# A change to a kernel

A Trainium2 kernel in raw Bass. Each change is traced through the code before it is run; then its result is given, and at the end why.

## The inputs

The reference program's inputs, by name, type and shape:

~~~text
x: float32 [32, 64, 128]
ctx_1024: float32 [32, 64, 128]
L0_xattn_Wq: float32 [128, 128]
L0_xattn_bq: float32 [128]
L0_xattn_Wk: float32 [128, 128]
L0_xattn_bk: float32 [128]
L0_xattn_Wv: float32 [128, 128]
L0_xattn_bv: float32 [128]
L0_xattn_Wo: float32 [128, 128]
L0_xattn_bo: float32 [128]
L0_ffn_router_w: float32 [8, 128]
L0_ffn_router_b: float32 [8]
L0_ffn_w1: float32 [8, 512, 128]
L0_ffn_b1: float32 [8, 512]
L0_ffn_w2: float32 [8, 128, 512]
L0_ffn_b2: float32 [8, 128]
L0_ffn_ln_w: float32 [128]
L0_ffn_ln_b: float32 [128]
~~~

## The kernel

This version passes the check below.

~~~python
from contextlib import ExitStack
import concourse.bass as bass
from concourse import mybir
ALU = mybir.AluOpType
ACT = mybir.ActivationFunctionType
AX = mybir.AxisListType
F32 = mybir.dt.float32
F16 = mybir.dt.float16
BF16 = mybir.dt.bfloat16
P = 128
D = 128
HEADS = 16
HD = D // HEADS
BATCH, SEQ = 32, 64
TOKENS = BATCH * SEQ
PAIRS = TOKENS // P
SLOTS = 3
STAGES = 4
EXPERTS = 8
FF = 512
FC = FF // P
BLOCKS = TOKENS // 512
BT = 512 // P
EPS_OUT = 1e-12
WARM = 10
CHUNK = 4
SCALE = float(HD) ** -0.5
EPS_IN = 1e-5
def attention(nc, x1, w_hi, w_lo, x, ctxT, w4, consts, bo, w_ffn):
    with ExitStack() as stack:
        def sb(name, shape, dt=F32):
            return stack.enter_context(nc.sbuf_tensor(name, shape, dt))
        def pb(name, shape, dt=F32):
            return stack.enter_context(nc.psum_tensor(name, shape, dt))
        def sem(name):
            return stack.enter_context(nc.semaphore(name))
        x_sb = sb("x_sb", [P, PAIRS, D])
        x_res = sb("x_res", [P, PAIRS, D])
        w_raw = sb("w_raw", [P, 2 * EXPERTS, 512])
        ctx_sb = [sb(f"ctx{i}", [P, P]) for i in range(SLOTS)]
        w = sb("w", [P, 4, D])
        cst = sb("cst", [P, P + 11])
        id32, mh, mm, b_col = cst[:, 0:P], cst[:, P:P + 4], cst[:, P + 4:P + 8], cst[:, P + 8:P + 11]
        bq_s = sb("bq_s", [P, 1])
        bo_row = sb("bo_row", [P, D])
        bv_mat = sb("bv_mat", [P, P])
        bvo = sb("bvo", [P, D])
        id16 = sb("id16", [P, P], F16)
        sel = sb("sel", [P, 4, 4, 96], F16)
        stats = sb("stats", [P, PAIRS, 6])
        mv = sb("mv", [P, PAIRS, 2])
        half = sb("half", [P, PAIRS])
        veps = sb("veps", [P, PAIRS])
        rstd = sb("rstd", [P, PAIRS])
        nmr = sb("nmr", [P, PAIRS])
        nmean = sb("nmean", [P, PAIRS])
        xh = [sb(f"xh{i}", [P, D]) for i in range(SLOTS)]
        xr = [sb(f"xr{i}", [P, D]) for i in range(SLOTS)]
        cols = [sb(f"cols{i}", [P, 2, P]) for i in range(SLOTS)]
        qk = [sb(f"qk{i}", [P, 2, P]) for i in range(SLOTS)]
        qk_hi = [sb(f"qk_hi{i}", [P, 2, P], F16) for i in range(SLOTS)]
        qk_lo = [sb(f"qk_lo{i}", [P, 2, P], F16) for i in range(SLOTS)]
        kbd = [sb(f"kbd{i}", [P, 4, P], F16) for i in range(SLOTS)]
        q_stack = [sb(f"q_stack{i}", [P, 4, P], F16) for i in range(SLOTS)]
        k_stack = [sb(f"k_stack{i}", [P, 4, P], F16) for i in range(SLOTS)]
        qbd = [sb(f"qbd{i}", [P, 4, 4, P], F16) for i in range(SLOTS)]
        vbd = [sb(f"vbd{i}", [P, 2, 8, 17]) for i in range(SLOTS)]
        nmax = [sb(f"nmax{i}", [P, 4, 32], F16) for i in range(SLOTS)]
        pT = [sb(f"pT{i}", [P, 4, 256]) for i in range(SLOTS)]
        rden = [sb(f"rden{i}", [P, 8, 2]) for i in range(SLOTS)]
        att = [sb(f"att{i}", [P, 8, 2, HD]) for i in range(SLOTS)]
        psS = pb("psS", [P, 2, 512])
        psT = pb("psT", [P, 2, 512])
        psR = [pb("psRq", [P, 4, P]), pb("psRk", [P, 4, P])]
        psA = pb("psA", [P, 512])
        psV = pb("psV", [P, 512])
        act_warm = sb("act_warm", [P, 1])
        warm = sb("warm", [P, 512], BF16)
        warm_ready = sem("warm_ready")
        x_in = [sem(f"x_in{c}") for c in range(PAIRS // CHUNK)]
        wraw_in = [sem(f"wraw_in{i}") for i in range(4)]
        hi_split = sem("hi_split")
        lo_split = sem("lo_split")
        ctx_in = sem("ctx_in")
        w_in = sem("w_in")
        c_in = sem("c_in")
        const_ready = sem("const_ready")
        pool_const = sem("pool_const")
        stats_raw = sem("stats_raw")
        stats_ready = sem("stats_ready")
        rs = sem("rs")
        bvo_ps = sem("bvo_ps")
        bvo_sb = sem("bvo_sb")
        res_ready = sem("res_ready")
        xh_ready = sem("xh_ready")
        xr_ready = sem("xr_ready")
        colsT = sem("colsT")
        cols_sb = sem("cols_sb")
        qkv_ps = sem("qkv_ps")
        qkv_sb = sem("qkv_sb")
        bd_ready = sem("bd_ready")
        s_ps = sem("s_ps")
        max_ready = sem("max_ready")
        mT_ps = sem("mT_ps")
        rep_ps = sem("rep_ps")
        rep_sb = sem("rep_sb")
        mT_sb = sem("mT_sb")
        qbd_ready = sem("qbd_ready")
        hi_ready = sem("hi_ready")
        t_ps = sem("t_ps")
        exp_ready = sem("exp_ready")
        pv_ps = sem("pv_ps")
        rden_ready = sem("rden_ready")
        att_ready = sem("att_ready")
        out_done = sem("out_done")
        x_t = x.rearrange("(t p) d -> p t d", p=P)
        block = stack.enter_context(nc.Block())
        def steps(engine, step):
            for v in range(STAGES):
                step(v, v)
            with engine.Fori(0, (PAIRS - STAGES) // SLOTS) as i:
                for k in range(SLOTS):
                    step(i * SLOTS + (STAGES + k), STAGES + k, True)
            for v in range(PAIRS, PAIRS + STAGES):
                step(v, v)
        def runs(v0, lag, steady):
            return steady or 0 <= v0 - lag < PAIRS
        @block.sync
        def _(sp):
            sp.dma_start(x_sb[:, 0:CHUNK, :], x_t[:, 0:CHUNK, :]).then_inc(x_in[0], 16)
            sp.dma_start(w[:], w4).then_inc(w_in, 16)
            sp.dma_start(ctx_sb[0][:], ctxT[:, 0:P]).then_inc(ctx_in, 16)
            for c in range(1, PAIRS // CHUNK):
                sp.dma_start(x_sb[:, c * CHUNK:(c + 1) * CHUNK, :],
                             x_t[:, c * CHUNK:(c + 1) * CHUNK, :]).then_inc(x_in[c], 16)
            for v in range(1, PAIRS):
                sp.wait_ge(ctx_in, 16 * v)
                if v >= SLOTS:
                    sp.wait_ge(qkv_ps, v - SLOTS + 1)
                sp.dma_start(ctx_sb[v % SLOTS][:], ctxT[:, v * P:(v + 1) * P]).then_inc(ctx_in, 16)
                if v == 2:
                    for i in range(4):
                        sp.dma_start(w_raw[:, 4 * i:4 * i + 4, :], w_ffn[:, 4 * i:4 * i + 4, :]).then_inc(wraw_in[i], 16)
        @block.gpsimd
        def _(pool):
            g = nc.gpsimd
            g.memset(half[:], -0.5).then_inc(pool_const, 1)
            for i in range(SLOTS):
                g.memset(vbd[i][:], 0.0).then_inc(pool_const, 1)
                g.memset(nmax[i][:], 0.0).then_inc(pool_const, 1)
            pool.wait_ge(pool_const, 1 + 2 * SLOTS)
            for i in range(SLOTS):
                g.memset(k_stack[i][96:P], 1.0).then_inc(pool_const, 1)
            pool.wait_ge(pool_const, 1 + 3 * SLOTS)
            for i in range(SLOTS):
                for b in range(2):
                    g.memset(vbd[i][64 * b:64 * b + 64, b, :, 16:17], 1.0).then_inc(pool_const, 1)
            pool.wait_ge(pool_const, 1 + 5 * SLOTS)
            def rstd_of(c):
                t = slice(c * CHUNK, (c + 1) * CHUNK)
                pool.wait_ge(stats_ready, (c + 1) * CHUNK)
                g.tensor_scalar(veps[:, t], mv[:, t, 1], EPS_IN, 1.0, ALU.add, ALU.mult).then_inc(rs, 1)
                g.tensor_scalar(nmean[:, t], mv[:, t, 0], -1.0, 1.0, ALU.mult, ALU.mult).then_inc(rs, 1)
                pool.wait_ge(rs, 4 * c + 2)
                g.tensor_tensor(rstd[:, t], veps[:, t], half[:, t], ALU.pow).then_inc(rs, 1)
                pool.wait_ge(rs, 4 * c + 3)
                g.tensor_tensor(nmr[:, t], nmean[:, t], rstd[:, t], ALU.mult).then_inc(rs, 1)
                pool.wait_ge(rs, 4 * c + 4)
            def normalise(v, s, reused):
                at = bass.ds(v, 1)
                g.tensor_tensor(xr[s][:], x_sb[:, at, :].rearrange("p a d -> p (a d)"),
                                rstd[:, at].to_broadcast([P, D]), ALU.mult).then_inc(xr_ready, 1)
                if reused:
                    pool.wait_ge(colsT, v - (SLOTS - 1))
                    pool.nop()
                pool.wait_ge(xr_ready, v + 1)
                pool.nop()
                g.tensor_tensor(xh[s][:], xr[s][:], nmr[:, at].to_broadcast([P, D]), ALU.add).then_inc(xh_ready, 1)
            def residual(v):
                at = bass.ds(v, 1)
                g.tensor_tensor(x_res[:, at, :].rearrange("p a d -> p (a d)"),
                                x_sb[:, at, :].rearrange("p a d -> p (a d)"), bvo[:], ALU.add).then_inc(res_ready, 1)
            def low_part(v):
                at = bass.ds(v, 1)
                pool.wait_ge(hi_split, v + 1)
                pool.nop()
                g.tensor_tensor(w_lo[:, at, :].rearrange("p a d -> p (a d)"),
                                w_raw[:, at, :].rearrange("p a d -> p (a d)"),
                                w_hi[:, at, :].rearrange("p a d -> p (a d)"), ALU.subtract).then_inc(lo_split, 1)
            rstd_of(0)
            for v in range(SLOTS):
                normalise(v, v, False)
            for c in range(1, PAIRS // CHUNK):
                rstd_of(c)
            normalise(SLOTS, 0, True)
            pool.wait_ge(bvo_sb, 1)
            with pool.Fori(0, (PAIRS - STAGES) // SLOTS) as i:
                for k in range(SLOTS):
                    residual(i * SLOTS + k)
                    normalise(i * SLOTS + (STAGES + k), (STAGES + k) % SLOTS, True)
                    low_part(i * SLOTS + k)
            for v in range(PAIRS - STAGES, PAIRS):
                residual(v)
                low_part(v)
        @block.vector
        def _(dve):
            v_ = nc.vector
            v_.memset(warm[:], 0.0).then_inc(warm_ready, 1)
            def chunk_stats(c):
                dve.wait_ge(x_in[c], 16)
                for t in range(c * CHUNK, (c + 1) * CHUNK):
                    v_.bn_stats(stats[:, t, :], x_sb[:, t, :]).then_inc(stats_raw, 1)
                for t in range(c * CHUNK, (c + 1) * CHUNK):
                    dve.wait_ge(stats_raw, t + 1)
                    v_.bn_aggr(mv[:, t, :], stats[:, t, :]).then_inc(stats_ready, 1)
            chunk_stats(0)
            dve.wait_ge(c_in, 32)
            v_.tensor_copy(id16[:], id32).then_inc(const_ready, 1)
            v_.memset(sel[:], 0.0).then_inc(const_ready, 1)
            v_.memset(bv_mat[:], 1.0).then_inc(const_ready, 1)
            v_.tensor_scalar(bq_s[:], b_col[:, 0:1], SCALE, None, ALU.mult).then_inc(const_ready, 1)
            dve.wait_ge(const_ready, 4)
            for i, blocks in enumerate(((0, 2), (1,), (0, 1), (2,))):
                for k in blocks:
                    v_.tensor_copy(sel[:, i, :, 32 * k:32 * k + 32],
                                   id16[:].rearrange("p (g c) -> p g c", g=4)).then_inc(const_ready, 1)
            v_.tensor_scalar(bv_mat[:], bv_mat[:], b_col[:, 2:3], None, ALU.mult).then_inc(const_ready, 1)
            dve.wait_ge(bvo_ps, 1)
            v_.tensor_tensor(bvo[:], psV[:, 0:D], bo_row[:], ALU.add).then_inc(bvo_sb, 1)
            for c in range(1, PAIRS // CHUNK):
                chunk_stats(c)
            def step(v, v0, steady=False):
                s = v0 % SLOTS
                s1, s2, s3 = (v0 - 1) % SLOTS, (v0 - 2) % SLOTS, (v0 - 3) % SLOTS
                def largest(h):
                    dve.wait_ge(s_ps, 2 * v - 1 + h)
                    v_.tensor_reduce(nmax[s1][:, 2 * h:2 * h + 2, 0:4],
                                     psS[:, :, 0:256].rearrange("p g (h k) -> p g h k", h=4),
                                     AX.X, ALU.max, negate=True).then_inc(max_ready, 1)
                if runs(v0, 1, steady):
                    largest(0)
                if runs(v0, 2, steady):
                    dve.wait_ge(mT_sb, v - 1)
                    for j in range(4):
                        last = v_.tensor_scalar(qbd[s2][:, :, j, :], q_stack[s2][:], mm[:, j:j + 1], None, ALU.mult)
                    last.then_inc(qbd_ready, 1)
                if runs(v0, 3, steady) or runs(v0, 4, steady):
                    dve.wait_ge(pv_ps, v - 2)
                if runs(v0, 3, steady):
                    pv = psV[:, P:P + 272].rearrange("p (h b c) -> p h b c", h=8, b=2)
                    v_.reciprocal(rden[s3][:], pv[:, :, :, 16]).then_inc(rden_ready, 1)
                if runs(v0, 4, steady):
                    dve.wait_ge(res_ready, v - 3)
                    t = bass.ds(v - 4, 1)
                    v_.tensor_tensor(x1[:, t, :].rearrange("p a d -> p (a d)"), psV[:, 0:D],
                                     x_res[:, t, :].rearrange("p a d -> p (a d)"), ALU.add).then_inc(out_done, 1)
                if runs(v0, 3, steady):
                    dve.wait_ge(rden_ready, v - 2)
                    for h2 in range(2):
                        r = slice(64 * h2, 64 * h2 + 64)
                        for b in range(2):
                            last = v_.tensor_tensor(att[s3][64 * b:64 * b + 64, :, h2, :],
                                                    pv[r, :, b, 8 * h2:8 * h2 + 8],
                                                    rden[s3][r, :, b:b + 1].to_broadcast([64, 8, 8]), ALU.mult)
                    last.then_inc(att_ready, 1)
                if runs(v0, 0, steady):
                    dve.wait_ge(qkv_sb, v + 1)
                    v_.tensor_copy(qk_hi[s][:], qk[s][:]).then_inc(hi_ready, 1)
                    dve.wait_ge(hi_ready, v + 1)
                    v_.tensor_tensor(qk_lo[s][:], qk[s][:], qk_hi[s][:], ALU.subtract)
                    for j in range(4):
                        last = v_.tensor_scalar(kbd[s][:, j, :], qk_hi[s][:, 1, :], mh[:, j:j + 1], None, ALU.mult)
                    last.then_inc(bd_ready, 1)
                if runs(v0, 1, steady):
                    largest(1)
            dve.wait_ge(pool_const, 1 + 5 * SLOTS)
            steps(dve, step)
        @block.scalar
        def _(act):
            a = nc.scalar
            a.dma_start(cst[:], consts).then_inc(c_in, 16)
            a.dma_start(bo_row[:], bo.to_broadcast([P, D])).then_inc(c_in, 16)
            act.wait_ge(pool_const, 1)
            a.activation(act_warm[:], half[:, 0:1], ACT.Exp)
            act.wait_ge(c_in, 32)
            act.wait_ge(const_ready, 11)
            act.wait_ge(pool_const, 1 + 5 * SLOTS)
            for i in range(4):
                act.wait_ge(wraw_in[i], 16)
            def step(v, v0, steady=False):
                s, s1, s2 = v0 % SLOTS, (v0 - 1) % SLOTS, (v0 - 2) % SLOTS
                first, last = runs(v0, 0, steady), runs(v0, 4, steady)
                if first or last:
                    act.wait_ge(colsT, v + 1)
                    c0, c1 = (0 if first else 1), (2 if last else 1)
                    a.copy(cols[s][:, c0:c1, :], psA[:, c0 * P:c1 * P]).then_inc(cols_sb, 1)
                if runs(v0, 1, steady):
                    act.wait_ge(rep_ps, v)
                    a.copy(q_stack[s1][0:96], psR[0][0:96])
                    a.copy(k_stack[s1][0:96], psR[1][0:96]).then_inc(rep_sb, 1)
                if runs(v0, 2, steady):
                    act.wait_ge(mT_ps, v - 1)
                    a.copy(q_stack[s2][96:P], psR[0][96:P].rearrange("p g q -> p (g q)")[:, 0:256].bitcast(F16)
                           .rearrange("p (g q) -> p g q", g=4)).then_inc(mT_sb, 1)
                if first:
                    act.wait_ge(qkv_ps, v + 1)
                    a.activation(qk[s][:, 1, :], psA[:, P:2 * P], ACT.Identity, bias=b_col[:, 1:2])
                    a.activation(qk[s][:, 0, :], psA[:, 0:P], ACT.Identity, bias=bq_s[:, 0:1], scale=SCALE)
                    for b in range(2):
                        r = slice(64 * b, 64 * b + 64)
                        ins = a.copy(vbd[s][r, b, :, 0:16],
                                     psA[r, 2 * P:3 * P].rearrange("p (h c) -> p h c", h=8))
                    ins.then_inc(qkv_sb, 1)
                if runs(v0, 2, steady):
                    act.wait_ge(t_ps, v - 1)
                    a.activation(pT[s2][:].rearrange("p g q -> p (g q)"), psT[:].rearrange("p a q -> p (a q)"),
                                 ACT.Exp).then_inc(exp_ready, 1)
                if runs(v0, 3, steady):
                    at = bass.ds(v - 3, 1)
                    a.copy(w_hi[:, at, :].rearrange("p a d -> p (a d)"),
                           w_raw[:, at, :].rearrange("p a d -> p (a d)")).then_inc(hi_split, 1)
            steps(act, step)
        @block.tensor
        def _(pe):
            t_ = nc.tensor
            pe.wait_ge(warm_ready, 1)
            for _ in range(WARM):
                t_.matmul(psS[:, 0, :], warm[:, 0:P], warm[:], start=True, stop=True)
            pe.wait_ge(w_in, 16)
            pe.wait_ge(const_ready, 11)
            t_.matmul(psV[:, 0:D], bv_mat[:], w[:, 3, :], start=True, stop=True).then_inc(bvo_ps, 1)
            def scores(v, v0, h):
                s1 = (v0 - 1) % SLOTS
                if h == 0:
                    pe.wait_ge(bd_ready, v)
                if v0 > 1 or h:
                    pe.wait_ge(max_ready, 2 * v - 2 + h)
                for gl in range(2):
                    g0 = 32 * (2 * h + gl)
                    for b in range(2):
                        c = slice(64 * b, 64 * b + 64)
                        last = t_.matmul(psS[c, gl, 0:256], qk_hi[s1][g0:g0 + 32, 0, c],
                                         kbd[s1][g0:g0 + 32, :, c], start=True, stop=True)
                last.then_inc(s_ps, 1)
            def step(v, v0, steady=False):
                s, s1, s2, s3, s4 = (v0 % SLOTS, (v0 - 1) % SLOTS, (v0 - 2) % SLOTS, (v0 - 3) % SLOTS,
                                     (v0 - 4) % SLOTS)
                if runs(v0, 0, steady) or runs(v0, 4, steady):
                    if v0 > 0 and runs(v0, 1, steady):
                        pe.wait_ge(qkv_sb, v)
                    if not runs(v0, 1, steady) and v0 > PAIRS:
                        pe.wait_ge(cols_sb, v)
                    if runs(v0, 0, steady):
                        pe.wait_ge(xh_ready, v + 1)
                        last = t_.transpose(psA[:, 0:P], xh[s][:], id32)
                    if runs(v0, 4, steady):
                        pe.wait_ge(att_ready, v - 3)
                        last = t_.transpose(psA[:, P:2 * P], att[s4][:].rearrange("p h b c -> p (h b c)"), id32)
                    last.then_inc(colsT, 1)
                if runs(v0, 1, steady):
                    scores(v, v0, 0)
                    if v0 > 1:
                        pe.wait_ge(rep_sb, v - 1)
                    for i in range(2):
                        for g in range(4):
                            t_.matmul(psR[i][0:96, g, :], sel[:, 2 * i, g, :], qk_hi[s1][:, i, :],
                                      start=True, stop=False)
                            last = t_.matmul(psR[i][0:96, g, :], sel[:, 2 * i + 1, g, :], qk_lo[s1][:, i, :],
                                             start=False, stop=True)
                    last.then_inc(rep_ps, 1)
                if runs(v0, 2, steady):
                    pe.wait_ge(max_ready, 2 * v - 2)
                    if v0 > 2:
                        pe.wait_ge(mT_sb, v - 2)
                    mT = psR[0][96:P].rearrange("p g q -> p (g q)")[:, 0:256].bitcast(F16)
                    for g in range(4):
                        last = t_.transpose(mT[:, P * g:P * g + P], nmax[s2][:, g, :], id16[:])
                    last.then_inc(mT_ps, 1)
                if runs(v0, 3, steady):
                    pe.wait_ge(exp_ready, v - 2)
                    if v0 > 3:
                        pe.wait_ge(att_ready, v - 3)
                    for hp in range(8):
                        last = t_.matmul(psV[:, P + 34 * hp:P + 34 * hp + 34],
                                         pT[s3][:, hp // 2, P * (hp % 2):P * (hp % 2) + P],
                                         vbd[s3][:, :, hp, :], start=True, stop=True)
                if runs(v0, 4, steady):
                    pe.wait_ge(cols_sb, v + 1)
                    last = t_.matmul(psV[:, 0:P], cols[s][:, 1, :], w[:, 3, :], start=True, stop=True)
                if runs(v0, 3, steady) or runs(v0, 4, steady):
                    last.then_inc(pv_ps, 1)
                if runs(v0, 0, steady):
                    pe.wait_ge(cols_sb, v + 1)
                    pe.wait_ge(ctx_in, 16 * v + 16)
                    t_.matmul(psA[:, 0:P], w[:, 0, :], cols[s][:, 0, :], start=True, stop=True)
                    t_.matmul(psA[:, P:2 * P], w[:, 1, :], ctx_sb[s][:], start=True, stop=True)
                    t_.matmul(psA[:, 2 * P:3 * P], ctx_sb[s][:], w[:, 2, :], start=True, stop=True).then_inc(qkv_ps, 1)
                if runs(v0, 1, steady):
                    scores(v, v0, 1)
                if runs(v0, 2, steady):
                    pe.wait_ge(qbd_ready, v - 1)
                    if v0 > 2:
                        pe.wait_ge(exp_ready, v - 2)
                    for g in range(4):
                        for b in range(2):
                            c = slice(64 * b, 64 * b + 64)
                            last = t_.matmul(psT[c, g // 2, 256 * (g % 2):256 * (g % 2) + 256],
                                             k_stack[s2][:, g, c], qbd[s2][:, g, :, c], start=True, stop=True)
                    last.then_inc(t_ps, 1)
            steps(pe, step)
def experts(nc, x1, w_hi, w_lo, rows, cols, b1, b2, out):
    with ExitStack() as stack:
        def sb(name, shape, dt=F32):
            return stack.enter_context(nc.sbuf_tensor(name, shape, dt))
        def pb(name, shape, dt=F32):
            return stack.enter_context(nc.psum_tensor(name, shape, dt))
        def sem(name):
            return stack.enter_context(nc.semaphore(name))
        row_sb = sb("row_sb", [P, 2 * D + 2 * EXPERTS])
        ln_w, ln_b = row_sb[:, 0:D], row_sb[:, D:2 * D]
        r_b, iota = row_sb[:, 2 * D:2 * D + EXPERTS], row_sb[:, 2 * D + EXPERTS:]
        col_sb = sb("col_sb", [P, P + EXPERTS])
        id32, r_w = col_sb[:, 0:P], col_sb[:, P:]
        b1_sb = sb("b1_sb", [P, EXPERTS, FC])
        b1_now = sb("b1_now", [P, FC])
        b2_sb = sb("b2_sb", [EXPERTS, D])
        half = sb("f_half", [P, PAIRS])
        mraw = sb("mraw", [P, PAIRS, 6])
        mv = sb("f_mv", [P, PAIRS, 2])
        veps = sb("f_veps", [P, PAIRS])
        rstd = sb("f_rstd", [P, PAIRS])
        oraw = sb("oraw", [P, PAIRS, 6])
        omv = sb("omv", [P, PAIRS, 2])
        oveps = sb("oveps", [P, PAIRS])
        orstd = sb("orstd", [P, PAIRS])
        acc = sb("acc", [P, PAIRS, D])
        xT = sb("xT", [P, TOKENS])
        xT_hi = sb("xT_hi", [P, TOKENS], F16)
        xT_lo = sb("xT_lo", [P, TOKENS], F16)
        logits = sb("logits", [P, PAIRS, EXPERTS])
        top = sb("top", [P, PAIRS, 8])
        top_i = sb("top_i", [P, PAIRS, 8], mybir.dt.uint32)
        top_f = sb("top_f", [P, PAIRS, 2])
        gap = sb("gap", [P, PAIRS])
        ratio = sb("ratio", [P, PAIRS])
        denom = sb("denom", [P, PAIRS])
        wt = sb("wt", [P, PAIRS, 2])
        one_hot = [sb(f"one_hot{i}", [P, PAIRS, EXPERTS]) for i in range(2)]
        cw = sb("cw", [P, PAIRS, EXPERTS])
        cwT = sb("cwT", [EXPERTS, TOKENS])
        h = [sb(f"h{i}", [P, FC, 512]) for i in range(2)]
        h_hi = [sb(f"h_hi{i}", [P, FC, 512], F16) for i in range(2)]
        h_lo = [sb(f"h_lo{i}", [P, FC, 512], F16) for i in range(2)]
        res = sb("res", [P, BT, D])
        psH = pb("psH", [P, FC, 512])
        psY = pb("psY", [P, 2, BT, D])
        psL = pb("psL", [P, PAIRS, EXPERTS])
        psC = pb("psC", [EXPERTS, 4 * P])
        row_in = sem("row_in")
        col_in = sem("col_in")
        bias_in = sem("bias_in")
        bias_set = sem("bias_set")
        half_set = sem("half_set")
        raw_done = sem("raw_done")
        mv_ready = sem("mv_ready")
        veps_ready = sem("veps_ready")
        rstd_ready = sem("f_rstd_ready")
        x2_ready = sem("x2_ready")
        x2T_ps = sem("x2T_ps")
        xT_ready = sem("xT_ready")
        xhi_ready = sem("xhi_ready")
        xlo_ready = sem("xlo_ready")
        logits_ps = sem("logits_ps")
        route = sem("route")
        gap_ready = sem("gap_ready")
        ratio_ready = sem("ratio_ready")
        cw_ready = sem("cw_ready")
        cwT_ps = sem("cwT_ps")
        cwT_ready = sem("cwT_ready")
        b2_ps = sem("b2_ps")
        b2_used = sem("b2_used")
        h_ps = sem("h_ps")
        gelu_ready = sem("gelu_ready")
        hhi_ready = sem("hhi_ready")
        split_ready = sem("split_ready")
        y_ps = sem("y_ps")
        y_added = sem("y_added")
        oraw_done = sem("oraw_done")
        omv_ready = sem("omv_ready")
        oveps_ready = sem("oveps_ready")
        orstd_ready = sem("orstd_ready")
        fin_done = sem("fin_done")
        x1b_ready = sem("x1b_ready")
        y_out = sem("y_out")
        stored = sem("stored")
        def tile(a, t):
            return a[:, t, :]
        block = stack.enter_context(nc.Block())
        @block.sync
        def _(sp):
            sp.dma_start(col_sb[:], cols).then_inc(col_in, 16)
            sp.dma_start(row_sb[:], rows.to_broadcast([P, 2 * D + 2 * EXPERTS])).then_inc(row_in, 16)
            sp.dma_start(b1_sb[:], b1).then_inc(bias_in, 16)
            sp.dma_start(b2_sb[:], b2).then_inc(bias_in, 16)
            out_t = out.rearrange("(t p) d -> p t d", p=P)
            for k in range(BLOCKS):
                sp.wait_ge(y_out, BT * (k + 1))
                sp.dma_start(out_t[:, BT * k:BT * k + BT, :], x1[:, BT * k:BT * k + BT, :]).then_inc(stored, 16)
            sp.wait_ge(stored, 16 * BLOCKS)
        @block.gpsimd
        def _(pool):
            g = nc.gpsimd
            g.memset(half[:], -0.5).then_inc(half_set, 1)
            for k in range(BLOCKS):
                t = slice(BT * k, BT * k + BT)
                pool.wait_ge(mv_ready, BT * (k + 1))
                g.tensor_scalar(veps[:, t], mv[:, t, 1], EPS_IN, 1.0, ALU.add, ALU.mult).then_inc(veps_ready, 1)
                pool.wait_ge(half_set, 1)
                pool.wait_ge(veps_ready, k + 1)
                g.tensor_tensor(rstd[:, t], veps[:, t], half[:, t], ALU.pow).then_inc(rstd_ready, 1)
            pool.wait_ge(row_in, 16)
            pool.wait_ge(x2_ready, PAIRS)
            for t in range(PAIRS):
                g.tensor_tensor(tile(x1, t), tile(x1, t), ln_b, ALU.add).then_inc(x1b_ready, 1)
            for k in range(BLOCKS):
                t = slice(BT * k, BT * k + BT)
                pool.wait_ge(omv_ready, BT * (k + 1))
                g.tensor_scalar(oveps[:, t], omv[:, t, 1], EPS_OUT, 1.0, ALU.add, ALU.mult).then_inc(oveps_ready, 1)
                pool.wait_ge(oveps_ready, k + 1)
                g.tensor_tensor(orstd[:, t], oveps[:, t], half[:, t], ALU.pow).then_inc(orstd_ready, 1)
        @block.vector
        def _(dve):
            v = nc.vector
            def split_x(k):
                dve.wait_ge(xT_ready, k + 1)
                c = slice(512 * k, 512 * k + 512)
                v.tensor_copy(xT_hi[:, c], xT[:, c]).then_inc(xhi_ready, 1)
                dve.wait_ge(xhi_ready, k + 1)
                v.tensor_tensor(xT_lo[:, c], xT[:, c], xT_hi[:, c], ALU.subtract).then_inc(xlo_ready, 1)
            for t in range(PAIRS):
                v.bn_stats(mraw[:, t, :], tile(x1, t)).then_inc(raw_done, 1)
            for t in range(PAIRS):
                dve.wait_ge(raw_done, t + 1)
                v.bn_aggr(mv[:, t, :], mraw[:, t, :]).then_inc(mv_ready, 1)
            for k in range(BLOCKS):
                dve.wait_ge(rstd_ready, k + 1)
                for t in range(BT * k, BT * k + BT):
                    v.tensor_scalar(tile(acc, t), tile(x1, t), mv[:, t, 0:1], rstd[:, t:t + 1],
                                    ALU.subtract, ALU.mult).then_inc(x2_ready, 1)
                if k:
                    split_x(k - 1)
            split_x(BLOCKS - 1)
            dve.wait_ge(row_in, 16)
            dve.wait_ge(logits_ps, BLOCKS)
            v.tensor_tensor(logits[:], psL[:], r_b.unsqueeze(1).to_broadcast([P, PAIRS, EXPERTS]),
                            ALU.add).then_inc(route, 1)
            dve.wait_ge(route, 1)
            for t in range(PAIRS):
                v.max(top[:, t, :], logits[:, t, :]).then_inc(route, 1)
            for t in range(PAIRS):
                dve.wait_ge(route, 2 + t)
                v.max_index(top_i[:, t, :], top[:, t, :], logits[:, t, :]).then_inc(route, 1)
            n = 1 + 2 * PAIRS
            v.tensor_tensor(gap[:], top[:, :, 1], top[:, :, 0], ALU.subtract).then_inc(gap_ready, 1)
            dve.wait_ge(route, n)
            v.tensor_copy(top_f[:], top_i[:, :, 0:2]).then_inc(route, 1)
            dve.wait_ge(route, n + 1)
            for i in range(2):
                v.tensor_tensor(one_hot[i][:], top_f[:, :, i:i + 1].to_broadcast([P, PAIRS, EXPERTS]),
                                iota.unsqueeze(1).to_broadcast([P, PAIRS, EXPERTS]), ALU.is_equal).then_inc(route, 1)
            dve.wait_ge(ratio_ready, 1)
            v.tensor_scalar(denom[:], ratio[:], 1.0, None, ALU.add).then_inc(route, 1)
            dve.wait_ge(route, n + 4)
            v.reciprocal(wt[:, :, 0], denom[:]).then_inc(route, 1)
            dve.wait_ge(route, n + 5)
            v.tensor_tensor(wt[:, :, 1], wt[:, :, 0], ratio[:], ALU.mult).then_inc(route, 1)
            dve.wait_ge(route, n + 6)
            for i in range(2):
                v.tensor_tensor(one_hot[i][:], one_hot[i][:], wt[:, :, i:i + 1].to_broadcast([P, PAIRS, EXPERTS]),
                                ALU.mult).then_inc(route, 1)
            dve.wait_ge(route, n + 8)
            v.tensor_tensor(cw[:], one_hot[0][:], one_hot[1][:], ALU.add).then_inc(cw_ready, 1)
            for k in range(BLOCKS):
                dve.wait_ge(b2_ps, k + 1)
                v.tensor_tensor(acc[:, BT * k:BT * k + BT, :], acc[:, BT * k:BT * k + BT, :], psY[:, k % 2],
                                ALU.add).then_inc(b2_used, 1)
            def split(item, k):
                for c in range(FC):
                    dve.wait_ge(gelu_ready, item * FC + (c + 1))
                    if k > 1 or not isinstance(item, int) or item > 1:
                        if c == 0:
                            dve.wait_ge(y_ps, item - 1)
                    v.tensor_copy(h_hi[k % 2][:, c, :], h[k % 2][:, c, :]).then_inc(hhi_ready, 1)
                    dve.wait_ge(hhi_ready, item * FC + (c + 1))
                    v.tensor_tensor(h_lo[k % 2][:, c, :], h[k % 2][:, c, :], h_hi[k % 2][:, c, :],
                                    ALU.subtract).then_inc(split_ready, 1)
            def add(item, e, k):
                dve.wait_ge(y_ps, item + 1)
                for t in range(BT * k, BT * k + BT):
                    last = v.scalar_tensor_tensor(tile(acc, t), psY[:, k % 2, t % BT, :],
                                                  cw[:, t, bass.ds(e, 1)], tile(acc, t), ALU.mult, ALU.add)
                last.then_inc(y_added, 1)
            for k in range(BLOCKS):
                split(k, k)
                if k:
                    add(k - 1, 0, k - 1)
                else:
                    dve.wait_ge(b2_used, BLOCKS)
            with dve.Fori(1, EXPERTS) as e:
                for k in range(BLOCKS):
                    split(e * BLOCKS + k, k + 2)
                    dve.wait_ge(y_added, e * BLOCKS + (k - 1))
                    add(e * BLOCKS + (k - 1), e - 1 if k == 0 else e, (k - 1) % BLOCKS)
            add(EXPERTS * BLOCKS - 1, EXPERTS - 1, BLOCKS - 1)
            dve.wait_ge(y_added, EXPERTS * BLOCKS)
            for t in range(PAIRS):
                v.bn_stats(oraw[:, t, :], tile(acc, t)).then_inc(oraw_done, 1)
            for t in range(PAIRS):
                dve.wait_ge(oraw_done, t + 1)
                v.bn_aggr(omv[:, t, :], oraw[:, t, :]).then_inc(omv_ready, 1)
            dve.wait_ge(x1b_ready, PAIRS)
            m = 0
            for k in range(BLOCKS):
                dve.wait_ge(orstd_ready, k + 1)
                for t in range(BT * k, BT * k + BT):
                    v.tensor_scalar(tile(acc, t), tile(acc, t), omv[:, t, 0:1], orstd[:, t:t + 1],
                                    ALU.subtract, ALU.mult).then_inc(fin_done, 1)
                for t in range(BT * k, BT * k + BT):
                    dve.wait_ge(fin_done, 2 * BT * k + t % BT + 1)
                    v.tensor_tensor(tile(acc, t), tile(acc, t), ln_w, ALU.mult).then_inc(fin_done, 1)
                for t in range(BT * k, BT * k + BT):
                    dve.wait_ge(fin_done, 2 * BT * k + BT + t % BT + 1)
                    v.tensor_tensor(tile(x1, t), tile(x1, t), tile(acc, t), ALU.add).then_inc(y_out, 1)
        @block.scalar
        def _(act):
            a = nc.scalar
            for k in range(BLOCKS):
                act.wait_ge(x2T_ps, k + 1)
                a.copy(xT[:, 512 * k:512 * k + 512], psH[:, k, :]).then_inc(xT_ready, 1)
            act.wait_ge(gap_ready, 1)
            a.activation(ratio[:], gap[:], ACT.Exp).then_inc(ratio_ready, 1)
            for k in range(BLOCKS):
                act.wait_ge(cwT_ps, k + 1)
                a.copy(cwT[:, 512 * k:512 * k + 512], psC[:]).then_inc(cwT_ready, 1)
            act.wait_ge(bias_in, 32)
            def gelu(item, e, k, reused):
                if k == 0:
                    if not isinstance(e, int):
                        act.wait_ge(gelu_ready, item * FC)
                    a.copy(b1_now[:], b1_sb[:, bass.ds(e, 1), :].rearrange("p a c -> p (a c)")).then_inc(bias_set, 1)
                    act.wait_ge(bias_set, e + 1)
                for c in range(FC):
                    act.wait_ge(h_ps, item * FC + (c + 1))
                    if reused:
                        act.wait_ge(split_ready, (item - 2) * FC + (c + 1))
                    a.activation(h[k % 2][:, c, :], psH[:, c, :], ACT.Gelu,
                                 bias=b1_now[:, c:c + 1]).then_inc(gelu_ready, 1)
            for k in range(BLOCKS):
                gelu(k, 0, k, k >= 2)
            with act.Fori(1, EXPERTS) as e:
                for k in range(BLOCKS):
                    gelu(e * BLOCKS + k, e, k, True)
        @block.tensor
        def _(pe):
            t_ = nc.tensor
            pe.wait_ge(col_in, 16)
            for k in range(BLOCKS + 1):
                if k < BLOCKS:
                    for t in range(BT * k, BT * k + BT):
                        pe.wait_ge(x2_ready, t + 1)
                        last = t_.transpose(psH[:, k, P * (t % BT):P * (t % BT) + P], tile(acc, t), id32)
                    last.then_inc(x2T_ps, 1)
                if k > 0:
                    pe.wait_ge(xT_ready, k)
                    for t in range(BT * k - BT, BT * k):
                        last = t_.matmul(psL[:, t, :], xT[:, P * t:P * t + P], r_w, start=True, stop=True)
                    last.then_inc(logits_ps, 1)
            pe.wait_ge(cw_ready, 1)
            pe.wait_ge(bias_in, 32)
            for k in range(BLOCKS):
                if k:
                    pe.wait_ge(cwT_ready, k)
                for t in range(BT * k, BT * k + BT):
                    last = t_.transpose(psC[:, P * (t % BT):P * (t % BT) + P], cw[:, t, :], id32)
                last.then_inc(cwT_ps, 1)
                pe.wait_ge(cwT_ready, k + 1)
                if k >= 2:
                    pe.wait_ge(b2_used, k - 1)
                for t in range(BT * k, BT * k + BT):
                    last = t_.matmul(psY[:, k % 2, t % BT, :], cwT[:, P * t:P * t + P], b2_sb[:], start=True, stop=True)
                last.then_inc(b2_ps, 1)
            def hidden(item, e, k, first):
                tok = slice(512 * k, 512 * k + 512)
                for c in range(FC):
                    if not first:
                        pe.wait_ge(gelu_ready, (item - 1) * FC + (c + 1))
                    w1_hi = w_hi[:, bass.ds(2 * e, 1), P * c:P * c + P].rearrange("p a f -> p (a f)")
                    w1_lo = w_lo[:, bass.ds(2 * e, 1), P * c:P * c + P].rearrange("p a f -> p (a f)")
                    t_.matmul(psH[:, c, :], w1_hi, xT_hi[:, tok], start=True, stop=False)
                    t_.matmul(psH[:, c, :], w1_hi, xT_lo[:, tok], start=False, stop=False)
                    t_.matmul(psH[:, c, :], w1_lo, xT_hi[:, tok], start=False, stop=True).then_inc(h_ps, 1)
            def output(item, e, k, reused):
                if reused:
                    pe.wait_ge(y_added, item - 1)
                for t in range(BT):
                    r = slice(P * t, P * t + P)
                    for c in range(FC):
                        if t == 0:
                            pe.wait_ge(split_ready, item * FC + (c + 1))
                        w2_hi = w_hi[:, bass.ds(2 * e + 1, 1), P * c:P * c + P].rearrange("p a f -> p (a f)")
                        w2_lo = w_lo[:, bass.ds(2 * e + 1, 1), P * c:P * c + P].rearrange("p a f -> p (a f)")
                        y = psY[:, k % 2, t, :]
                        t_.matmul(y, h_hi[k % 2][:, c, r], w2_hi, start=c == 0, stop=False)
                        t_.matmul(y, h_hi[k % 2][:, c, r], w2_lo, start=False, stop=False)
                        last = t_.matmul(y, h_lo[k % 2][:, c, r], w2_hi, start=False, stop=c == FC - 1)
                last.then_inc(y_ps, 1)
            pe.wait_ge(xlo_ready, BLOCKS)
            for k in range(BLOCKS):
                hidden(k, 0, k, k == 0)
                if k == 1:
                    pe.wait_ge(b2_used, BLOCKS)
                if k:
                    output(k - 1, 0, k - 1, k > 2)
            with pe.Fori(1, EXPERTS) as e:
                for k in range(BLOCKS):
                    hidden(e * BLOCKS + k, e, k, False)
                    output(e * BLOCKS + (k - 1), e - 1 if k == 0 else e, (k - 1) % BLOCKS, True)
            output(EXPERTS * BLOCKS - 1, EXPERTS - 1, BLOCKS - 1, True)
def xattn_moe_kernel(nc, x, ctxT, w4, consts, bo, w_ffn, rows, cols, b1, b2, out):
    with ExitStack() as stack:
        x1 = stack.enter_context(nc.sbuf_tensor("x1", [P, PAIRS, D], F32))
        w_hi = stack.enter_context(nc.sbuf_tensor("w_hi", [P, 2 * EXPERTS, 512], F16))
        w_lo = stack.enter_context(nc.sbuf_tensor("w_lo", [P, 2 * EXPERTS, 512], F16))
        attention(nc, x1, w_hi, w_lo, x, ctxT, w4, consts, bo, w_ffn)
        experts(nc, x1, w_hi, w_lo, rows, cols, b1, b2, out)
def kernel(**inputs):
    import numpy as np
    import concourse.bacc as bacc
    from concourse.bass_utils import run_bass_kernel_spmd
    d = {name: np.asarray(a) for name, a in inputs.items()}
    att = {name: d["L0_xattn_" + name] for name in ("Wq", "Wk", "Wv", "Wo", "bq", "bk", "bv", "bo")}
    ffn = {name: d["L0_ffn_" + name] for name in
           ("router_w", "router_b", "w1", "b1", "w2", "b2", "ln_w", "ln_b")}
    p = np.arange(P)
    eye = np.eye(P, dtype=np.float32)
    own_group = ((p[:, None] // HD) % 4 == np.arange(4)).astype(np.float32)
    own_row = (np.where(p[:, None] < 96, (p[:, None] // HD) % 4, p[:, None] - 96) == np.arange(4)).astype(np.float32)
    w1 = ffn["w1"].transpose(2, 0, 1)
    w2 = ffn["w2"].transpose(2, 0, 1).reshape(FC, P, EXPERTS, D).transpose(1, 2, 0, 3).reshape(P, EXPERTS, FF)
    arrays = {
        "x_rows": d["x"].reshape(TOKENS, D),
        "ctxT": d["ctx_1024"].reshape(TOKENS, D).T,
        "w4": np.stack([att[name].T for name in ("Wq", "Wk", "Wv", "Wo")], 1),
        "consts": np.concatenate([eye, own_group, own_row] + [att[b].reshape(D, 1) for b in ("bq", "bk", "bv")], 1),
        "bo": att["bo"].reshape(1, D),
        "w_ffn": np.stack([w1, w2], 2).reshape(P, 2 * EXPERTS, FF),
        "rows": np.concatenate([ffn["ln_w"], ffn["ln_b"], ffn["router_b"],
                                np.arange(EXPERTS, dtype=np.float32)]).reshape(1, -1),
        "cols": np.concatenate([eye, ffn["router_w"].T], 1),
        "b1": ffn["b1"].reshape(EXPERTS, FC, P).transpose(2, 0, 1),
        "b2": ffn["b2"],
    }
    arrays = {name: np.ascontiguousarray(a) for name, a in arrays.items()}
    nc = bacc.Bacc("TRN2", target_bir_lowering=False, num_devices=1)
    args = [nc.dram_tensor(name, a.shape, mybir.dt.from_np(a.dtype), kind="ExternalInput").ap()
            for name, a in arrays.items()]
    out = nc.dram_tensor("out", (TOKENS, D), F32, kind="ExternalOutput").ap()
    xattn_moe_kernel(nc, *args, out)
    r = run_bass_kernel_spmd(nc, [arrays], core_ids=[0])
    return r.results[0]["out"].reshape(BATCH, SEQ, D)
~~~

## The check

Each version is built for the chip and then run in the instruction-level simulator with its race detector on. The run must end, and the outputs must be finite and agree with the reference within bounds. A version can fail by a data race, a semaphore race, a deadlock, NaN or inf, wrong values, a read of memory that it has not written, or a refusal by the build. The simulator fills memory that was never written with NaN and refuses most reads of bytes that still belong to an earlier tile.

## Change 1, to the kernel above

~~~diff
--- before.py
+++ after.py
@@ -94,10 +94,14 @@
         res_ready = sem("res_ready")
         xh_ready = sem("xh_ready")
         xr_ready = sem("xr_ready")
-        colsT = sem("colsT")
-        cols_sb = sem("cols_sb")
+        xT_ps = sem("xT_ps")
+        xT_sb = sem("xT_sb")
+        attT_ps = sem("attT_ps")
+        attT_sb = sem("attT_sb")
+        lo_ready = sem("lo_ready")
         qkv_ps = sem("qkv_ps")
-        qkv_sb = sem("qkv_sb")
+        qk_sb = sem("qk_sb")
+        v_sb = sem("v_sb")
         bd_ready = sem("bd_ready")
         s_ps = sem("s_ps")
         max_ready = sem("max_ready")
@@ -171,7 +175,7 @@
                 g.tensor_tensor(xr[s][:], x_sb[:, at, :].rearrange("p a d -> p (a d)"),
                                 rstd[:, at].to_broadcast([P, D]), ALU.mult).then_inc(xr_ready, 1)
                 if reused:
-                    pool.wait_ge(colsT, v - (SLOTS - 1))
+                    pool.wait_ge(xT_ps, v - (SLOTS - 1))
                     pool.nop()
                 pool.wait_ge(xr_ready, v + 1)
                 pool.nop()
@@ -239,11 +243,20 @@
                                      AX.X, ALU.max, negate=True).then_inc(max_ready, 1)
                 if runs(v0, 1, steady):
                     largest(0)
+                if runs(v0, 0, steady):
+                    dve.wait_ge(qk_sb, v + 1)
+                    v_.tensor_copy(qk_hi[s][:], qk[s][:]).then_inc(hi_ready, 1)
                 if runs(v0, 2, steady):
                     dve.wait_ge(mT_sb, v - 1)
                     for j in range(4):
                         last = v_.tensor_scalar(qbd[s2][:, :, j, :], q_stack[s2][:], mm[:, j:j + 1], None, ALU.mult)
                     last.then_inc(qbd_ready, 1)
+                if runs(v0, 0, steady):
+                    dve.wait_ge(hi_ready, v + 1)
+                    v_.tensor_tensor(qk_lo[s][:], qk[s][:], qk_hi[s][:], ALU.subtract).then_inc(lo_ready, 1)
+                    for j in range(4):
+                        last = v_.tensor_scalar(kbd[s][:, j, :], qk_hi[s][:, 1, :], mh[:, j:j + 1], None, ALU.mult)
+                    last.then_inc(bd_ready, 1)
                 if runs(v0, 3, steady) or runs(v0, 4, steady):
                     dve.wait_ge(pv_ps, v - 2)
                 if runs(v0, 3, steady):
@@ -263,14 +276,6 @@
                                                     pv[r, :, b, 8 * h2:8 * h2 + 8],
                                                     rden[s3][r, :, b:b + 1].to_broadcast([64, 8, 8]), ALU.mult)
                     last.then_inc(att_ready, 1)
-                if runs(v0, 0, steady):
-                    dve.wait_ge(qkv_sb, v + 1)
-                    v_.tensor_copy(qk_hi[s][:], qk[s][:]).then_inc(hi_ready, 1)
-                    dve.wait_ge(hi_ready, v + 1)
-                    v_.tensor_tensor(qk_lo[s][:], qk[s][:], qk_hi[s][:], ALU.subtract)
-                    for j in range(4):
-                        last = v_.tensor_scalar(kbd[s][:, j, :], qk_hi[s][:, 1, :], mh[:, j:j + 1], None, ALU.mult)
-                    last.then_inc(bd_ready, 1)
                 if runs(v0, 1, steady):
                     largest(1)
             dve.wait_ge(pool_const, 1 + 5 * SLOTS)
@@ -289,28 +294,33 @@
                 act.wait_ge(wraw_in[i], 16)
             def step(v, v0, steady=False):
                 s, s1, s2 = v0 % SLOTS, (v0 - 1) % SLOTS, (v0 - 2) % SLOTS
-                first, last = runs(v0, 0, steady), runs(v0, 4, steady)
-                if first or last:
-                    act.wait_ge(colsT, v + 1)
-                    c0, c1 = (0 if first else 1), (2 if last else 1)
-                    a.copy(cols[s][:, c0:c1, :], psA[:, c0 * P:c1 * P]).then_inc(cols_sb, 1)
+                if runs(v0, 0, steady):
+                    act.wait_ge(xT_ps, v + 1)
+                    a.copy(cols[s][:, 0, :], psA[:, 0:P]).then_inc(xT_sb, 1)
                 if runs(v0, 1, steady):
                     act.wait_ge(rep_ps, v)
                     a.copy(q_stack[s1][0:96], psR[0][0:96])
                     a.copy(k_stack[s1][0:96], psR[1][0:96]).then_inc(rep_sb, 1)
+                if runs(v0, 0, steady):
+                    act.wait_ge(qkv_ps, v + 1)
+                    a.activation(qk[s][:, 1, :], psA[:, P:2 * P], ACT.Identity, bias=b_col[:, 1:2])
+                    a.activation(qk[s][:, 0, :], psA[:, 0:P], ACT.Identity, bias=bq_s[:, 0:1],
+                                 scale=SCALE).then_inc(qk_sb, 1)
                 if runs(v0, 2, steady):
                     act.wait_ge(mT_ps, v - 1)
                     a.copy(q_stack[s2][96:P], psR[0][96:P].rearrange("p g q -> p (g q)")[:, 0:256].bitcast(F16)
                            .rearrange("p (g q) -> p g q", g=4)).then_inc(mT_sb, 1)
-                if first:
-                    act.wait_ge(qkv_ps, v + 1)
-                    a.activation(qk[s][:, 1, :], psA[:, P:2 * P], ACT.Identity, bias=b_col[:, 1:2])
-                    a.activation(qk[s][:, 0, :], psA[:, 0:P], ACT.Identity, bias=bq_s[:, 0:1], scale=SCALE)
+                if runs(v0, 4, steady):
+                    act.wait_ge(attT_ps, v - 3)
+                    a.copy(cols[(v0 - 4) % SLOTS][:, 1, :], psA[:, 3 * P:4 * P]).then_inc(attT_sb, 1)
+                if runs(v0, 0, steady):
+                    if v0 >= SLOTS:
+                        act.wait_ge(pv_ps, v - 2)
                     for b in range(2):
                         r = slice(64 * b, 64 * b + 64)
                         ins = a.copy(vbd[s][r, b, :, 0:16],
                                      psA[r, 2 * P:3 * P].rearrange("p (h c) -> p h c", h=8))
-                    ins.then_inc(qkv_sb, 1)
+                    ins.then_inc(v_sb, 1)
                 if runs(v0, 2, steady):
                     act.wait_ge(t_ps, v - 1)
                     a.activation(pT[s2][:].rearrange("p g q -> p (g q)"), psT[:].rearrange("p a q -> p (a q)"),
@@ -345,20 +355,13 @@
             def step(v, v0, steady=False):
                 s, s1, s2, s3, s4 = (v0 % SLOTS, (v0 - 1) % SLOTS, (v0 - 2) % SLOTS, (v0 - 3) % SLOTS,
                                      (v0 - 4) % SLOTS)
-                if runs(v0, 0, steady) or runs(v0, 4, steady):
-                    if v0 > 0 and runs(v0, 1, steady):
-                        pe.wait_ge(qkv_sb, v)
-                    if not runs(v0, 1, steady) and v0 > PAIRS:
-                        pe.wait_ge(cols_sb, v)
-                    if runs(v0, 0, steady):
-                        pe.wait_ge(xh_ready, v + 1)
-                        last = t_.transpose(psA[:, 0:P], xh[s][:], id32)
-                    if runs(v0, 4, steady):
-                        pe.wait_ge(att_ready, v - 3)
-                        last = t_.transpose(psA[:, P:2 * P], att[s4][:].rearrange("p h b c -> p (h b c)"), id32)
-                    last.then_inc(colsT, 1)
+                if runs(v0, 0, steady):
+                    if v0 > 0:
+                        pe.wait_ge(qk_sb, v)
+                    pe.wait_ge(xh_ready, v + 1)
+                    t_.transpose(psA[:, 0:P], xh[s][:], id32).then_inc(xT_ps, 1)
                 if runs(v0, 1, steady):
-                    scores(v, v0, 0)
+                    pe.wait_ge(lo_ready, v)
                     if v0 > 1:
                         pe.wait_ge(rep_sb, v - 1)
                     for i in range(2):
@@ -368,6 +371,14 @@
                             last = t_.matmul(psR[i][0:96, g, :], sel[:, 2 * i + 1, g, :], qk_lo[s1][:, i, :],
                                              start=False, stop=True)
                     last.then_inc(rep_ps, 1)
+                if runs(v0, 0, steady):
+                    if v0 > 0:
+                        pe.wait_ge(v_sb, v)
+                    pe.wait_ge(xT_sb, v + 1)
+                    pe.wait_ge(ctx_in, 16 * v + 16)
+                    t_.matmul(psA[:, 0:P], w[:, 0, :], cols[s][:, 0, :], start=True, stop=True)
+                    t_.matmul(psA[:, P:2 * P], w[:, 1, :], ctx_sb[s][:], start=True, stop=True)
+                    t_.matmul(psA[:, 2 * P:3 * P], ctx_sb[s][:], w[:, 2, :], start=True, stop=True).then_inc(qkv_ps, 1)
                 if runs(v0, 2, steady):
                     pe.wait_ge(max_ready, 2 * v - 2)
                     if v0 > 2:
@@ -376,25 +387,27 @@
                     for g in range(4):
                         last = t_.transpose(mT[:, P * g:P * g + P], nmax[s2][:, g, :], id16[:])
                     last.then_inc(mT_ps, 1)
+                if runs(v0, 1, steady):
+                    scores(v, v0, 0)
+                if runs(v0, 4, steady):
+                    pe.wait_ge(att_ready, v - 3)
+                    if v0 > 4:
+                        pe.wait_ge(attT_sb, v - 4)
+                    t_.transpose(psA[:, 3 * P:4 * P], att[s4][:].rearrange("p h b c -> p (h b c)"),
+                                 id32).then_inc(attT_ps, 1)
                 if runs(v0, 3, steady):
                     pe.wait_ge(exp_ready, v - 2)
-                    if v0 > 3:
+                    if v0 > 3 and not runs(v0, 4, steady):
                         pe.wait_ge(att_ready, v - 3)
                     for hp in range(8):
                         last = t_.matmul(psV[:, P + 34 * hp:P + 34 * hp + 34],
                                          pT[s3][:, hp // 2, P * (hp % 2):P * (hp % 2) + P],
                                          vbd[s3][:, :, hp, :], start=True, stop=True)
                 if runs(v0, 4, steady):
-                    pe.wait_ge(cols_sb, v + 1)
-                    last = t_.matmul(psV[:, 0:P], cols[s][:, 1, :], w[:, 3, :], start=True, stop=True)
+                    pe.wait_ge(attT_sb, v - 3)
+                    last = t_.matmul(psV[:, 0:P], cols[s4][:, 1, :], w[:, 3, :], start=True, stop=True)
                 if runs(v0, 3, steady) or runs(v0, 4, steady):
                     last.then_inc(pv_ps, 1)
-                if runs(v0, 0, steady):
-                    pe.wait_ge(cols_sb, v + 1)
-                    pe.wait_ge(ctx_in, 16 * v + 16)
-                    t_.matmul(psA[:, 0:P], w[:, 0, :], cols[s][:, 0, :], start=True, stop=True)
-                    t_.matmul(psA[:, P:2 * P], w[:, 1, :], ctx_sb[s][:], start=True, stop=True)
-                    t_.matmul(psA[:, 2 * P:3 * P], ctx_sb[s][:], w[:, 2, :], start=True, stop=True).then_inc(qkv_ps, 1)
                 if runs(v0, 1, steady):
                     scores(v, v0, 1)
                 if runs(v0, 2, steady):
~~~

### Trace

1. Hunks in order.
   - Semaphores: `colsT`, `cols_sb`, `qkv_sb` go. `xT_ps`, `xT_sb`, `attT_ps`, `attT_sb`, `lo_ready`, `qk_sb`, `v_sb` come.
   - Pool: the `xh` reuse wait moves to `xT_ps`.
   - Vector: the `qk_hi` copy moves up before `qbd`; `qk_lo` and `kbd` move before the `pv_ps` wait. The old block at the end goes.
   - Scalar: one `cols` copy becomes two. The qk activations move ahead of the mT copy, the attended copy reads `psA[:, 3 * P:4 * P]`, and the `vbd` copies gain a `pv_ps` wait.
   - Tensor: the x transpose stands alone, QKV moves before mT, and `scores(v, v0, 0)` moves after mT. The attended transpose goes to `psA[:, 3P:4P]`, and its projection uses `cols[s4]`.

2. Pool. `xT_ps` reaches v-2 after step v-3's transpose, which read the same `xh` slot. At v=3 the wait is for 1, from step 0. This closes.

3. Counts. `xT_sb`, `qk_sb`, `v_sb`, `lo_ready` and `bd_ready` read v+1 after step v. `attT_ps` and `attT_sb` start at step 4 and read v-3. `pv_ps` and `att_ready` start at step 3 and read v-2, up to 16 for `att_ready` at step 18. Step 19 waits for `att_ready` 16, which arrives. Each semaphore has one incrementing engine.

4. Could the new order deadlock? Take v=7.
   - PE needs `qk_sb` 7, `lo_ready` 7, `rep_sb` 6 and `v_sb` 7, all from step 6 of other engines. `xT_sb` 8 comes from ACT's first act of step 7.
   - mT needs `max_ready` 12 (step 6) and `mT_sb` 5. The h=0 scores need `bd_ready` 7. The attended transpose needs `att_ready` 4 (step 6).
   - PV needs `exp_ready` 5 (step 6). The projection needs `attT_sb` 4, which ACT gives before the `vbd` copies wait for `pv_ps` 5.
   - The h=1 scores need `max_ready` 13, DVE's first act of step 7. T needs `qbd_ready` 6. DVE gets there after `qk_sb` 8 and `mT_sb` 6, both given by ACT from `qkv_ps` 8 and `mT_ps` 6, already issued.
   No cycle. At v=0 DVE waits only for `qk_sb` 1. At v=19 only the attended transpose, copy, projection and `out_done` run. This closes.

5. SBUF reuse.
   - `vbd[s]` at step v was last read by PV of step v. `act.wait_ge(pv_ps, v - 2)` covers exactly that, at v=3 with value 1. The next PV read, at v+3, follows `v_sb`, or `exp_ready` in the tail.
   - DVE writes `qk_hi[s]`, `qk_lo[s]` and `kbd[s]` at step v after `largest(0)` met `s_ps` 2v-1. That comes from PE's step v, beyond the step v-2 readers of the slot.
   - `qk[s]` is overwritten after `rep_ps` v, which followed `lo_ready` v, hence DVE's reads of step v-3.
   - `cols[s4][:, 1]` was read by the projection of step v-3. PE matmuls complete in program order, so `attT_ps` v-3 covers it. `cols[s][:, 0]` likewise through `xT_ps` v+1.
   - `att` is rewritten at step v+2 after `pv_ps` v, later than the transpose of step v.
   - Replication reads `qk_hi` and `qk_lo` after `lo_ready` v, itself after `hi_ready`.

6. `psA` by bytes. Columns 0:P are rewritten by the x transpose after `qk_sb` v, and by QKV after `xT_sb` v+1. Columns P:2P were read before `qk_sb` v. Columns 2P:3P are covered by `v_sb` v. Columns 3P:4P are covered by `attT_sb` v-4, the previous copy. Byte for byte nothing is unordered.

7. `psA` by bank. `psA = pb("psA", [P, 512])` is 2048 bytes a partition, one bank, over all four quadrants. The Trainium skill's PSUM page says TensorE writing and ScalarE reading one bank × quadrant at once raises a collision, even at disjoint columns. Byte order is therefore not enough. The old code waited for `qkv_sb`, after every ACT read, before any new transpose.

8. Can the x transpose of step 8 meet the `vbd` copies of step 7? PE waits for `qk_sb` 8, incremented by the q activation of step 7. ACT still has the mT copy, the attended copy and
   `ins = a.copy(vbd[s][r, b, :, 0:16], psA[r, 2 * P:3 * P]...)`
   ahead of it. Before reaching step 8, PE passed `attT_sb` 4, given before those copies, `max_ready` 13 and `qbd_ready` 6, both from DVE, and `exp_ready` 5 from ACT's step 6. `xh_ready` 9 is Pool's and leans on `xT_ps` 6. None needs `v_sb` 8. PE first waits for that in front of QKV of step 8, after `t_.transpose(psA[:, 0:P], ...)`. ACT's copies also start only after `pv_ps` 5, late in PE's step 7. Nothing orders the write against these reads. The suspicion stands.

9. Does the first trip already show it? Step 0: ACT gives `qk_sb` 1 and goes straight on to the two `vbd` copies from psA columns 256:384. PE's step 0 ends at `qkv_ps` 1. Step 1 waits for `qk_sb` 1 and `xh_ready` 2, the latter prepared by Pool before its loop. The transpose into columns 0:128 is then released just as the copies begin. An actual overlap is likely.

10. Second pair. At step 7 ACT's qk activations read columns 0:2P after `qkv_ps` 8. PE runs on through mT and the h=0 scores, then writes columns 3P:4P after `att_ready` 4 and `attT_sb` 3. Neither follows `qk_sb` 8. This too is unordered in the bank, though the work between makes overlap less certain.

11. Other banks.
    - `psR[0]`: replication uses partitions 0:96 and mT uses 96:128, separate quadrants.
    - `psV`: PV and the projection at v>3 follow `att_ready` v-3, which DVE gives after the `x1` read and the `att` reads of step v-1. The shortened wait condition is met by the attended transpose's wait.
    - `psS` is guarded by `max_ready` and `psT` by `exp_ready`.

12. Operands. The fp32 transpose into fp32 PSUM columns 384:512 stays in one bank. Engines and dtypes are unchanged, and no buffer grows. The build has no new reason to refuse.

13. Weighing. Dependencies by bytes, values and progress all close. The one fault is unordered PE writes and ACT reads in the `psA` bank, first possible at step 1 between the x transpose and the `vbd` copies of step 0. A checker that orders PSUM only by bytes would let it through. The check names a PSUM bank conflict as a race, so the forecast is a data race.

Verdict before the run: it fails with a data race (chance of passing: 33 in 100).

### Result

The version failed with a data race.

~~~text
PsumBankConflict: PSUM bank conflict (core 0): PE WRITE(psA) and the earlier Activation READ(psA) both use PSUM bank 6, partitions 0-31, and nothing orders them: the earlier instruction is Activation instruction #7 and engine PE is only synchronized with Activation instructions through #6.
Prior Instruction I-673 : ACT TensorCopy out=[dt.float32@vbd0_set:[[272, 64], [17, 8], [1, 16]]] in=[dt.float32@psA_set+256:[[512, 64], [1, 128]]] 
Current Instruction I-869 :  PE Matmult wait:S[xh_ready]>=2 out=[dt.float32@psA_set:[[512, 128], [1, 128]]] in=[dt.float32@cst_set:[[139, 128], [1, 128]], dt.float32@xh1_set:[[128, 128], [1, 128]]] start_tensor_calc=True stop_tensor_calc=True is_transpose=True tile_size=(128, 128) tile_position=(0, 0)  update:S[xT_ps]++1
~~~

## Trying a fix

Steps 8 and 9 found it: Activation #7 is the `vbd0` copy, I-869 the `xh1` transpose, bank 6 is `psA`. The transpose needs `v_sb` v. Step 10's attended transpose needs `qk_sb` v+1, or at step 16, without x transpose, `v_sb` 16.

~~~diff
--- before.py
+++ after.py
@@ -358,5 +358,5 @@
                 if runs(v0, 0, steady):
                     if v0 > 0:
-                        pe.wait_ge(qk_sb, v)
+                        pe.wait_ge(v_sb, v)
                     pe.wait_ge(xh_ready, v + 1)
                     t_.transpose(psA[:, 0:P], xh[s][:], id32).then_inc(xT_ps, 1)
@@ -394,4 +394,8 @@
                     if v0 > 4:
                         pe.wait_ge(attT_sb, v - 4)
+                    if runs(v0, 0, steady):
+                        pe.wait_ge(qk_sb, v + 1)
+                    elif v0 == PAIRS:
+                        pe.wait_ge(v_sb, v)
                     t_.transpose(psA[:, 3 * P:4 * P], att[s4][:].rearrange("p h b c -> p (h b c)"),
                                  id32).then_inc(attT_ps, 1)
~~~

All Activation reads of `psA` in a step now precede the next step's first write. The attended transpose follows the q and k reads, and its copy precedes `vbd`. The new risk is deadlock: `v_sb` v needs only `pv_ps` and `attT_ps` from the preceding PE step, and `qk_sb` v+1 needs the QKV already issued. At step 16 the count is exactly 16. No cycle appears; an unseen race elsewhere is the remaining risk. Chance of passing: 88 in 100.

The patched version passed the check.

The run confirms that the build, values and order hold in the simulator; no chip ran the patched version. It cures the fault and gives up overlapping the x transpose with the preceding `vbd` copies. The older `v_sb` wait before QKV is now redundant. No run tested the attended-transpose waits alone. The forecast's "needs only" is false: ACT's preceding step also waits for `xT_ps`, `rep_ps`, `qkv_ps` and `mT_ps`, all from work that PE has already issued, so the conclusion holds.

## Why change 1 failed

The rule, bank × quadrant rather than bytes, comes from the Trainium skill's PSUM page. Before change 1, `qkv_sb`, incremented on the last `vbd` copy, ordered ACT's reads before the next transposes up to step 16; `cols_sb` did so from step 17 on.

A chip would be harmed when the accesses overlap: that page says the collision raises an error and readers mostly get wrong data.

The trace in hindsight. The forecast was right and its cause is the message's cause. Steps 7 to 9 decided it: one bank, `v_sb` waited for too late, and the pair at step 1. Three side remarks are false. Step 7 says that the old code waited for `qkv_sb` before any new transpose; at steps 17 to 19 it waited for `cols_sb` instead, which also followed the last ACT read of `psA`. Step 13 says that the check names a PSUM bank conflict as a race; the printed check lists a data race but no PSUM bank conflict, and it is the result with its message that shows the bank conflict counted as a failure of that kind. Step 4 says "At v=0 DVE waits only for `qk_sb` 1"; the code also has `dve.wait_ge(hi_ready, v + 1)`, value 1, which DVE's own copy supplies, so its conclusion holds.

Step 6 credits `attT_sb` v-4 for columns 3P:4P. Inside the loop `if v0 > 4` leaves that wait out at v = 4, 7, 10 and 13. At 7, 10 and 13 the wait before the preceding step's projection gives the same order, and at 4 there is no earlier copy.

Step 10's second pair is real by the code, though no run reported it; the patched version orders it. Step 13's doubt about a checker that orders PSUM only by bytes is settled: this one goes by bank. The trace left the tail case unnamed: step 16's attended transpose against step 15's `vbd` copies.

To carry over. When one semaphore on a shared PSUM bank is split into several, check each PE write against the ScalarE and VectorE accesses, reads and writes alike, anywhere in that bank and quadrant, and the accesses of those two engines against each other, not just those to the same columns.
